# A change to a kernel

A Trainium2 kernel in raw Bass. Each change is traced through the code before it is run; then its result is given, and at the end why.

## The inputs

The reference program's inputs, by name, type and shape:

~~~text
x: float32 [625, 512]
src: int32 [20000]
dst: int32 [20000]
edge_type_8: int32 [20000]
L0_gnn_W_self: float32 [512, 512]
L0_gnn_b_self: float32 [512]
L0_gnn_W_rel: float32 [16, 512, 512]
L0_gnn_b_rel: float32 [16, 512]
L0_ffn_router_w: float32 [8, 512]
L0_ffn_router_b: float32 [8]
L0_ffn_fc1_w: float32 [8, 2048, 512]
L0_ffn_fc1_b: float32 [8, 2048]
L0_ffn_fc2_w: float32 [8, 512, 1024]
L0_ffn_fc2_b: float32 [8, 512]
~~~

## The kernel

This version passes the check below. Parts that the changes do not touch are left out, as marked.

~~~python
from contextlib import ExitStack
import concourse.bass as bass
from concourse import mybir
F32 = mybir.dt.float32
F16 = mybir.dt.float16
I32 = mybir.dt.int32
U32 = mybir.dt.uint32
ACT = mybir.ActivationFunctionType
ALU = mybir.AluOpType
AX_X = mybir.AxisListType.X
P = 128
NODES = 625
D = 512
KD = D // P
NT = (NODES + P - 1) // P
PADDED = NT * P
LAST = NODES - (NT - 1) * P
EDGES = 20000
RELS = 8
EXPERTS = 8
HID = 1024
KH = HID // P
EP = 125
EC = EDGES // EP
EDGE_CHUNKS = (EDGES + NT * (P - 1)) // P
COLS_PER_REL = EC // RELS
COLS_PER_TILE = COLS_PER_REL // NT
RING = 20
HALF = RING // 2
SEG = 2 * COLS_PER_REL
TAIL = EDGE_CHUNKS - 4 * SEG
assert TAIL == 1 and SEG == 2 * RING
CH = 1024
REL_CHUNKS = 2
GNN_CHUNKS = REL_CHUNKS * (2 * RELS + 1)
SLOTS = 12
COUNTS = 400
RAW = 4
PASSES = (2 * NODES + EXPERTS * P) // P
BIAS2_BANKS = (2, 3, 4, 5, 7)
SX = 64.0
SW = 64.0
SH = 64.0
SA = 16.0
LN_EPS = 1e-5
def build(nc, x, src, dst, rel, gnn_w, b_self, b_rel, router_w, router_b, ffn_w, fc1_b, fc2_b, out):
    with ExitStack() as ctx:
        def sb(name, shape, dt):
            return ctx.enter_context(nc.sbuf_tensor(name, shape, dt))
        def sem(name):
            return ctx.enter_context(nc.semaphore(name))
        x_sb = sb("x_sb", [P, NT, D], F32)
        xT_hi = sb("xT_hi", [P, KD, PADDED], F16)
        xT_lo = sb("xT_lo", [P, KD, PADDED], F16)
        w_raw = sb("w_raw", [P, RAW, CH], F32)
        w_hi = sb("w_hi", [P, SLOTS, CH], F16)
        w_lo = sb("w_lo", [P, SLOTS, CH], F16)
        def self_sb(t):
            return (w_hi[:, KH + t, :] if t < 4 else w_lo[:, KH, :]).bitcast(F32)
        scratch = sb("scratch", [P, 2 * NT * 1024 + (RING + 1) * 1024 + 20 * 456 + (SEG + 1) * P], F16)
        cut = [0]
        def part(cols):
            cut[0] += cols
            return scratch[:, cut[0] - cols:cut[0]]
        rows_out = part(2 * NT * 1024).rearrange("p (q t c) -> p q t c", q=2, t=NT)
        gathered = part((RING + 1) * 1024).rearrange("p (s c) -> p s c", c=1024)
        sort_hot = part(20 * 456).rearrange("p (s c) -> p s c", c=456)
        countT = sort_hot[:, 0:3, :].rearrange("p s c -> p (s c)")[0:2 * RELS, 0:2 * PADDED].bitcast(F32)
        dest_hot = part((SEG + 1) * P).rearrange("p (s c) -> p s c", c=P)
        cut[0] = 2 * NT * 1024
        def edge_part(rows, dt):
            return part(2 * rows * EC).bitcast(dt).rearrange("p (n c) -> p n c", c=EC)
        edge_in = edge_part(3, I32)
        edge_t = edge_part(2, I32)
# ... lines 75 to 83 left out
        cut[0] = 0
        w_hi2 = part(SLOTS * CH).rearrange("p (s c) -> p s c", s=SLOTS)
        w_lo2 = part(SLOTS * CH).rearrange("p (s c) -> p s c", s=SLOTS)
        wset = ((w_hi, w_lo), (w_hi2, w_lo2))
        xr_hi = part(NT * D).rearrange("p (t n) -> p t n", t=NT)
        xr_lo = part(NT * D).rearrange("p (t n) -> p t n", t=NT)
        slot_hot = part(NT * P).rearrange("p (t n) -> p t n", t=NT)
        xg_hi = part(KD * P).rearrange("p (k n) -> p k n", k=KD)
        xg_lo = part(KD * P).rearrange("p (k n) -> p k n", k=KD)
        aT_hi = part(KH * P).rearrange("p (k n) -> p k n", k=KH)
        aT_lo = part(KH * P).rearrange("p (k n) -> p k n", k=KH)
        silu = part(2 * KH * P).bitcast(F32).rearrange("p (k n) -> p k n", k=KH)
        glu = part(2 * KH * P).bitcast(F32).rearrange("p (k n) -> p k n", k=KH)
        acc = part(2 * NT * D).bitcast(F32).rearrange("p (t n) -> p t n", t=NT)
        y_sb = part(2 * D).bitcast(F32)
        cwT = part(2 * PADDED).bitcast(F32)[0:EXPERTS, :]
        in_pass = part(2 * NT * EXPERTS * NT).bitcast(F32)\
            .rearrange("p (c e t) -> p c e t", c=NT, e=EXPERTS)
        xn = sb("xn", [P, 2, D], F32)
        b_rel_sb = sb("b_rel_sb", [2 * RELS, D], F32)
        rel_hot = sb("rel_hot", [P, 2, EDGE_CHUNKS, RELS], F16)
        count = sb("count", [P, NT, 2 * RELS], F32)
        b_self_row = w_lo[:, KH + 1, :].bitcast(F32)
        ident = sb("ident", [P, P], F32)
        zeros = sb("zeros", [P, D], F16)
        iota_f = sb("iota_f", [P, 176], F32)
        iota_h = sb("iota_h", [P, 176], F16)
        iota_i = sb("iota_i", [P, 176], I32)
        before = sb("before", [P, P], F32)
        ones = sb("ones", [P, EC], F32)
        stats = sb("stats", [P, NT, 6], F32)
        mv = sb("mv", [P, NT, 2], F32)
        rstd = sb("rstd", [P, NT], F32)
        std = sb("std", [P, NT], F32)
        packed = sb("packed", [P, 2, EC, 2], F16)
        packed_pair = packed[:, :, :, :].rearrange("p l c v -> p (l c v)").bitcast(F32)
        part_sum = sb("part_sum", [P, 2, NT], F32)
# ... lines 121 to 134 left out
        ring_idx = sb("ring_idx", [P, RING + 1], U32)
        rw_raw = sb("rw_raw", [P, KD * EXPERTS], F32)
        rw_hi = sb("rw_hi", [P, KD * EXPERTS], F16)
        rw_lo = sb("rw_lo", [P, KD * EXPERTS], F16)
        rb_row = sb("rb_row", [P, EXPERTS], F32)
        logits = sb("logits", [P, NT, EXPERTS], F32)
        top = sb("top", [P, NT, 8], F32)
        top_i = sb("top_i", [P, NT, 8], U32)
        top_if = sb("top_if", [P, NT, 8], F32)
        soft = sb("soft", [P, 4, NT], F32)
        valid = sb("valid", [P, NT], F32)
        hot1 = sb("hot1", [P, NT, EXPERTS], F32)
        hot2 = sb("hot2", [P, NT, EXPERTS], F32)
        mask = sb("mask", [P, NT, EXPERTS], F32)
        cum = sb("cum", [P, NT, EXPERTS], F32)
        pos = sb("pos", [P, NT, EXPERTS], F32)
        cw_a = sb("cw_a", [P, NT, EXPERTS], F32)
        cw = sb("cw", [P, NT, EXPERTS], F32)
        np_f = sb("np_f", [P, EXPERTS], F32)
        np_i = sb("np_i", [P, EXPERTS], I32)
        end_f = sb("end_f", [P, EXPERTS], F32)
        first_f = sb("first_f", [P, EXPERTS], F32)
        plan_i = sb("plan_i", [1, EXPERTS, 2], I32)
        y_row = sb("y_row", [P, 2, NT], F32)
        y_idx = sb("y_idx", [P, 2, NT], U32)
        b1 = sb("b1", [P, EXPERTS * 2 * KH], F32)
        b1_s = sb("b1_s", [P, EXPERTS * 2 * KH], F32)
        b2 = sb("b2", [EXPERTS, D], F32)
        ps = ctx.enter_context(nc.psum_tensor("ps", [P, 8, 512], F32))
        ps_flat = ps[:, :, :].rearrange("p b n -> p (b n)")
        rows_dram = nc.dram_tensor("rows_dram", [2 * RELS * PADDED, 2 * D], F16, kind="Internal").ap()
        y_dram = nc.dram_tensor("y_dram", [(PASSES + NT - 1) * P, D], F32, kind="Internal").ap()
        rows_by_rel = rows_dram.rearrange("(r t p) c -> p r t c", p=P, t=NT)
        s_x = sem("x_loaded")
        s_xpad = sem("x_pad_zeroed")
        s_edges = sem("edges_loaded")
        s_small = sem("small_loaded")
        s_raw = [sem(f"w_raw_loaded{s}") for s in range(RAW)]
        s_const = sem("consts_ready")
        s_pool = sem("pool_chain")
        s_dve = sem("dve_chain")
        s_var = sem("var_ready")
# ... lines 177 to 205 left out
        s_gnn = sem("gnn_out_ready")
        s_lg = sem("logits_ready")
        s_dif = sem("top_diff_ready")
        s_exp = sem("top_exp_ready")
        s_cw = sem("cw_ready")
        s_cwt = sem("cw_transposed")
        s_cwc = sem("cwT_copied")
        s_b2 = sem("bias2_summed")
        s_acc = sem("acc_started")
        s_cum = sem("expert_counts_ready")
        s_epre = sem("expert_prefix_done")
        s_plan = sem("passes_planned")
        s_xrh = sem("xr_hi_ready")
        s_xrl = sem("xr_lo_ready")
        s_slot = sem("slot_hot_ready")
        s_disp = sem("tokens_brought")
        s_xgh = sem("xg_hi_ready")
        s_xgl = sem("xg_lo_ready")
        s_fc1 = sem("fc1_group_done")
        s_silu = sem("silu_ready")
        s_glu = sem("glu_ready")
        s_ahi = sem("a_hi_ready")
        s_alo = sem("a_lo_ready")
        s_fc2 = sem("fc2_done")
        s_y = sem("y_ready")
        s_yst = sem("y_stored")
        s_yfree = sem("y_free")
        s_turn = sem("turn")
        s_yzero = sem("y_dram_zeroed")
        s_ygat = [sem(f"y_gathered{t}") for t in range(NT)]
        s_done = sem("tile_done")
# ... lines 237 to 241 left out
        def pairs(eng, expert):
            with eng.Fori(0, EXPERTS // 2 - 1) as i:
                expert(2 * i, 0, False)
                expert(2 * i + 1, 1, False)
            expert(EXPERTS - 2, 0, False)
            expert(EXPERTS - 1, 1, True)
        def plan_of(kind, e):
            _, (first, count) = nc.values_load_multi_w_load_instructions(
                plan_i[0:1, bass.ds(e, 1), :].rearrange("p e n -> p (e n)"), engines=[kind],
                min_val=0, max_val=PASSES - 1)
            return first, count
        def passes(eng, kind, e, do):
            first, count = plan_of(kind, e)
            do(e, 0, first, True)
            with eng.If(count > 1):
                with eng.Fori(1, NT) as c:
                    with eng.If(count > c):
                        do(e, c, first + c, False)
        @block.sync
        def _(sp):
            for n, a in enumerate((src, dst, rel)):
                sp.dma_start(edge_in[0:EP, n, :], a.rearrange("(p c) -> p c", c=EC)).then_inc(s_edges, 16)
            sp.dma_start(x_sb[:, 0:NT - 1, :],
# ... lines 265 to 268 left out
            def load_gnn(chunk, slot):
                sp.dma_start(w_raw[:, slot, :], gnn_w[bass.ds(chunk, 1), :, :].rearrange("a p c -> p (a c)"))\
                    .then_inc(s_raw[slot], 16)
            load_gnn(0, 0)
# ... lines 273 to 284 left out
            def relation(r, q):
                sp.wait_ge(s_wlo, 2 * r + 2)
                load_gnn(2 * r + 2, 2 * (1 - q))
                load_gnn(2 * r + 3, 2 * (1 - q) + 1)
                sp.wait_ge(s_rlo, NT * (r + 1))
                sp.dma_start(rows_by_rel[:, bass.ds(r, 1), :, :].rearrange("p r t c -> p (r t) c"),
                             rows_out[:, q, :, :]).then_inc(s_store[q], 16)
# ... lines 292 to 311 left out
        def _(pool):
            links = [0]
            def link(ins):
                links[0] += 1
                ins.then_inc(s_pool, 1)
                pool.wait_ge(s_pool, links[0])
            link(pool.memset(ident[:, :], 0.0))
            pool.affine_select(out=ident[:, :], in_=ident[:, :], compare_op=ALU.not_equal, fill=1.0, base=0,
# ... lines 320 to 324 left out
            link(pool.tensor_copy(iota_f[:, :], iota_i[:, :]))
            pool.tensor_copy(iota_h[:, :], iota_f[:, :]).then_inc(s_const, 1)
            pool.memset(zeros[:, :], 0.0).then_inc(s_const, 1)
            pool.memset(ones[:, :], 1.0).then_inc(s_const, 1)
# ... lines 329 to 331 left out
            def gather(l, slot):
                pool.indirect_dma_start(gathered[:, slot, :], None, rows_dram[0:(l + 1) * RELS * PADDED, :],
                                        bass.IndirectOffsetOnAxis(ap=ring_idx[:, slot:slot + 1], axis=0))\
                    .then_inc(s_gat[slot], 16)
            def gather_half(l, a, h, batch, summed):
                if summed is not None:
                    pool.wait_ge(s_seg, summed)
                    pool.sem_inc(s_idx, 1)
                at = l * EDGE_CHUNKS + RING * a + HALF * h
                pool.tensor_copy(ring_idx[:, HALF * h:HALF * h + HALF],
                                 row_idx[:, :, :].rearrange("p l c -> p (l c)")[:, bass.ds(at, HALF)])\
                    .then_inc(s_idx, 1)
                pool.wait_ge(s_idx, batch)
                pool.sem_inc(s_pool, 1)
                for s in range(HALF * h, HALF * h + HALF):
                    gather(l, s)
            turns = EDGE_CHUNKS // RING
            for l in range(2):
# ... lines 350 to 353 left out
                for h in range(2):
                    gather_half(l, 0, h, base + (h + 1) * (1 + l), None if l == 0 else
                                EDGE_CHUNKS - TAIL - RING + HALF * (h + 1))
                first = base + 2 * (1 + l)
# ... lines 358 to 362 left out
                    pool.wait_ge(s_seg, EDGE_CHUNKS)
                pool.tensor_copy(ring_idx[:, RING:RING + 1],
                                 row_idx[:, l, EDGE_CHUNKS - 1:EDGE_CHUNKS]).then_inc(s_idx, 1)
                pool.wait_ge(s_idx, first + 4 * (turns - 1) + 1)
                gather(l, RING)
            for n in range(KH, SLOTS):
                pool.wait_ge(s_whi, GNN_CHUNKS + n + 1)
                pool.tensor_scalar(w_raw[:, n % RAW, :], w_raw[:, n % RAW, :], SW, None, ALU.mult)\
                    .then_inc(s_scaled, 1)
                pool.wait_ge(s_scaled, n - KH + 1)
                pool.tensor_tensor(w_lo[:, n, :], w_raw[:, n % RAW, :], w_hi[:, n, :], ALU.subtract)\
                    .then_inc(s_wlo, 1)
            pool.wait_ge(s_yzero, 32)
            pool.wait_ge(s_plan, 1)
            pool.sem_inc(s_yfree, 1)
            def expert(e, parity, last):
                def one(e, c, q, main):
                    pool.wait_ge(s_y, q + 2)
                    pool.sem_inc(s_pool, 1)
                    pool.dma_start(y_dram[bass.ds(q * P, P), :], y_sb).then_inc(s_yst, 16)
                    pool.wait_ge(s_yst, 16 * q + 16)
                    pool.sem_inc(s_yfree, 1)
                passes(pool, mybir.EngineType.Pool, e, one)
            pairs(pool, expert)
            pool.wait_ge(s_wlo, GNN_CHUNKS + EXPERTS * SLOTS)
            for t in range(NT):
                for n in range(2):
                    if t == RAW and n == 0:
                        pool.wait_ge(s_done, 1)
                    pool.indirect_dma_start(w_raw[:, t % RAW, n * D:(n + 1) * D], None, y_dram[0:PASSES * P, :],
                                            bass.IndirectOffsetOnAxis(ap=y_idx[:, n, t:t + 1], axis=0))\
                        .then_inc(s_ygat[t], 16)
        @block.scalar
        def _(act):
            def split_hi(slot, raw, loaded, to=w_hi):
                act.wait_ge(s_raw[raw], loaded)
                act.activation(to[:, slot, :], w_raw[:, raw, :], ACT.Copy, scale=SW).then_inc(s_whi, 1)
            def layer_norm_part(n):
                act.wait_ge(s_var, n + 1)
                act.activation(std[:, :], rstd[:, :], ACT.Sqrt).then_inc(s_std, 1)
                for t in range(NT):
                    act.wait_ge(s_xT, NT * n + t + 1)
                    act.activation(xT_hi[:, :, t * P:(t + 1) * P],
                                   ps[:, 5 + t % 2, :].rearrange("p (k m) -> p k m", k=KD),
                                   ACT.Copy, scale=SX).then_inc(s_xhi, 1)
                    if n == 1:
                        act.activation(xr_hi[:, t, :], xn[:, t % 2, :], ACT.Copy, scale=SX).then_inc(s_xrh, 1)
            layer_norm_part(0)
            split_hi(0, 0, 16)
            split_hi(1, 1, 16)
            act.wait_ge(s_small, 16 * 5)
            act.activation(rw_hi[:, :], rw_raw[:, :], ACT.Copy, scale=SW).then_inc(s_rwh, 1)
            def relation(r, q, i):
                for t in range(NT):
                    if t >= NT - 2:
                        slot = 2 * (1 - q) + t - (NT - 2)
                        if t == NT - 2 and not (isinstance(r, int) and r == 0):
                            act.wait_ge(s_tr, NT * r)
                        split_hi(slot, slot, 16 * (i + 1) + 16 * q)
                    act.wait_ge(s_tr, NT * r + t + 1)
                    if t == 0 and not (isinstance(i, int) and i == 0):
                        act.wait_ge(s_store[q], 16 * i)
                    act.activation(rows_out[:, q, t, 0:D], ps[:, 5 + (q + t) % 2, :], ACT.Copy,
                                   scale=SH / (SX * SW)).then_inc(s_rhi, 1)
            relation(0, 0, 0)
# ... lines 428 to 431 left out
            for t in range(NT):
                act.wait_ge(s_tr, 2 * RELS * NT + t + 1)
                act.activation(self_sb(t), ps[:, 5 + t % 2, :], ACT.Copy, scale=1.0 / (SX * SW))\
                    .then_inc(s_self, 1)
            def split_ffn(e, n, parity):
                used = GNN_CHUNKS // RAW + (1 if n % RAW < GNN_CHUNKS % RAW else 0)
                split_hi(n, n % RAW, 48 * e + 16 * (n // RAW + used + 1), wset[parity][0])
            for j in range(KH):
                split_ffn(0, j, 0)
            layer_norm_part(1)
            for j in range(KH, SLOTS):
                split_ffn(0, j, 0)
            act.wait_ge(s_dif, 1)
            act.activation(soft[:, 1, :], soft[:, 0, :], ACT.Exp).then_inc(s_exp, 1)
            act.wait_ge(s_plan, 1)
            act.sem_inc(s_y, 1)
            def expert(e, parity, last):
                def one(e, c, q, main):
                    split = main and not last
                    act.wait_ge(s_disp, q + 2)
                    act.activation(xg_hi[:, :, :], ps[:, 0, :].rearrange("p (k n) -> p k n", k=KD), ACT.Copy)\
                        .then_inc(s_xgh, 1)
                    for g, chunks in enumerate((range(7), range(7, 11))):
                        for n in chunks if split else ():
                            split_ffn(e + 1, n, 1 - parity)
                        act.wait_ge(s_fc1, 2 * q + g + 1)
                        act.sem_inc(s_turn, 1)
                        for j in range(4 * g, 4 * g + 4):
                            act.activation(silu[:, j, :], ps[:, 2 + 2 * g, (j % 4) * P:(j % 4 + 1) * P], ACT.Silu,
                                           bias=b1[:, bass.ds(2 * KH * e + j, 1)], scale=1.0 / (SX * SW))\
                                .then_inc(s_silu, 1)
                        act.wait_ge(s_glu, 2 * q + g + 1)
                        act.activation(aT_hi[:, 4 * g:4 * g + 4, :], glu[:, 4 * g:4 * g + 4, :], ACT.Copy,
                                       scale=SA / (SX * SW)).then_inc(s_ahi, 1)
                    if split:
                        split_ffn(e + 1, SLOTS - 1, 1 - parity)
                    act.wait_ge(s_yfree, q + 1)
                    act.wait_ge(s_fc2, q + 1)
                    act.activation(y_sb, ps[:, 6, :], ACT.Copy, scale=1.0 / (SA * SW)).then_inc(s_y, 1)
                passes(act, mybir.EngineType.Activation, e, one)
            pairs(act, expert)
        @block.vector
        def _(dve):
            links = [0]
            def link(ins):
                links[0] += 1
                ins.then_inc(s_dve, 1)
                dve.wait_ge(s_dve, links[0])
            def split_lo(slot, raw, hi_count, hi=w_hi, lo=w_lo):
                dve.wait_ge(s_whi, hi_count)
                dve.scalar_tensor_tensor(out=lo[:, slot, :], in0=w_raw[:, raw, :], scalar=SW,
                                         in1=hi[:, slot, :], op0=ALU.mult, op1=ALU.subtract)\
                    .then_inc(s_wlo, 1)
            def layer_norm_part(n):
                for t in range(NT):
# ... lines 487 to 497 left out
                def normalise(t):
                    if t >= 2:
                        dve.wait_ge(s_xT, NT * n + t - 1)
                        if n == 1:
                            dve.wait_ge(s_xrl, t - 1)
                    dve.tensor_scalar(xn[:, t % 2, :], x_sb[:, t, :], mv[:, t, 0:1], rstd[:, t:t + 1],
                                      ALU.subtract, ALU.mult).then_inc(s_xn, 1)
                def low(t):
                    dve.wait_ge(s_xhi, NT * n + t + 1)
                    dve.scalar_tensor_tensor(
                        out=xT_lo[:, :, t * P:(t + 1) * P],
                        in0=ps[:, 5 + t % 2, :].rearrange("p (k m) -> p k m", k=KD), scalar=SX,
                        in1=xT_hi[:, :, t * P:(t + 1) * P], op0=ALU.mult, op1=ALU.subtract)\
                        .then_inc(s_xlo, 1)
                    if n == 1:
                        dve.wait_ge(s_xrh, t + 1)
                        dve.scalar_tensor_tensor(out=xr_lo[:, t, :], in0=xn[:, t % 2, :], scalar=SX,
                                                 in1=xr_hi[:, t, :], op0=ALU.mult, op1=ALU.subtract)\
                            .then_inc(s_xrl, 1)
# ... lines 517 to 525 left out
            E = slice(0, EP)
# ... lines 527 to 584 left out
            def sort_hots(r, t, first):
                if not first:
                    dve.wait_ge(s_sorted, COLS_PER_REL * r + COLS_PER_TILE * (t + 1) - COLS_PER_REL)
                for u in range(COLS_PER_TILE):
                    s = COLS_PER_TILE * t + u
                    col = bass.ds(COLS_PER_REL * r + s, 1)
                    dve.tensor_scalar(sort_hot[E, s, 0:P], iota_h[E, 0:P], pos_lo[E, col], None, ALU.is_equal)
                    dve.tensor_scalar(sort_hot[E, s, P:P + 2 * EDGE_CHUNKS].bitcast(F32), iota_f[E, 0:EDGE_CHUNKS],
                                      pos_hi[E, col], packed_pair[E, col], ALU.is_equal, ALU.mult)\
                        .then_inc(s_hot, 1)
            def dest_hots(l, j, slots):
                for n, s in enumerate(slots):
                    dve.tensor_scalar(dest_hot[:, s, :], iota_h[:, 0:P], dest_f[:, l, bass.ds(j + n, 1)], None,
                                      ALU.is_equal).then_inc(s_dhot, 1)
            def relation(r, q, first, second):
                for t in range(NT):
# ... lines 601 to 689 left out
            for e in range(EXPERTS):
                dve.scalar_tensor_tensor(out=hot1[:, :, e], in0=top_if[:, :, 0], scalar=float(e),
                                         in1=valid[:, :], op0=ALU.is_equal, op1=ALU.mult)
                ins = dve.scalar_tensor_tensor(out=hot2[:, :, e], in0=top_if[:, :, 1], scalar=float(e),
                                               in1=valid[:, :], op0=ALU.is_equal, op1=ALU.mult)
            link(ins)
            link(dve.tensor_tensor(mask[:, :, :], hot1[:, :, :], hot2[:, :, :], ALU.add))
            link(dve.tensor_copy(cum[:, 0, :], mask[:, 0, :]))
            for t in range(1, NT):
                link(dve.tensor_tensor(cum[:, t, :], cum[:, t - 1, :], mask[:, t, :], ALU.add))
            dve.sem_inc(s_cum, 1)
            dve.wait_ge(s_exp, 1)
            link(dve.tensor_scalar(soft[:, 0, :], soft[:, 1, :], 1.0, None, ALU.add))
            link(dve.reciprocal(soft[:, 2, :], soft[:, 0, :]))
            link(dve.tensor_tensor(soft[:, 3, :], soft[:, 1, :], soft[:, 2, :], ALU.mult))
            def by_tile(a):
                return a.rearrange("p (t a) -> p t a", a=1).to_broadcast([P, NT, EXPERTS])
            def by_expert(a):
                return a.rearrange("p (a e) -> p a e", a=1).to_broadcast([P, NT, EXPERTS])
            dve.tensor_tensor(cw_a[:, :, :], hot1[:, :, :], by_tile(soft[:, 2, :]), ALU.mult)
            link(dve.tensor_tensor(cw[:, :, :], hot2[:, :, :], by_tile(soft[:, 3, :]), ALU.mult))
            dve.tensor_tensor(cw[:, :, :], cw[:, :, :], cw_a[:, :, :], ALU.add).then_inc(s_cw, 1)
            dve.wait_ge(s_epre, 1)
            early = ps[:, 7, 0:EXPERTS]
            total = ps[:, 7, 16:16 + EXPERTS]
            link(dve.tensor_scalar(np_f[:, :], total, float(P - 1), None, ALU.add))
            link(dve.tensor_copy(np_i[:, :], np_f[:, :]))
            link(dve.tensor_scalar(np_i[:, :], np_i[:, :], 7, None, ALU.logical_shift_right))
            link(dve.tensor_copy(end_f[:, :], np_i[:, :]))
            link(dve.tensor_scalar(np_f[:, :], end_f[:, :], 1.0, None, ALU.max))
            link(dve.tensor_tensor_scan(end_f[:, :], ones[:, 0:EXPERTS], np_f[:, :], 0.0, ALU.mult, ALU.add))
            dve.tensor_copy(plan_i[:, :, 1], np_f[0:1, :])
            link(dve.tensor_tensor(first_f[:, :], end_f[:, :], np_f[:, :], ALU.subtract))
            dve.tensor_copy(plan_i[:, :, 0], first_f[0:1, :])
            link(dve.tensor_tensor(pos[:, :, :], cum[:, :, :], mask[:, :, :], ALU.subtract))
            link(dve.tensor_tensor(pos[:, :, :], pos[:, :, :], by_expert(early), ALU.add))
            link(dve.scalar_tensor_tensor(out=cum[:, :, :], in0=pos[:, :, :], scalar=1.0, in1=mask[:, :, :],
                                          op0=ALU.add, op1=ALU.mult))
            for c in range(NT):
                ins = dve.tensor_scalar(in_pass[:, c, :, :], cum[:, :, :].rearrange("p t e -> p e t"),
                                        -1.0 - P * c, None, ALU.add)
            link(ins)
            dve.sem_inc(s_plan, 1)
            def rows_of_tokens():
                link(dve.tensor_scalar(np_f[:, :], first_f[:, :], float(P), None, ALU.mult))
                link(dve.tensor_tensor(pos[:, :, :], pos[:, :, :], by_expert(np_f[:, :]), ALU.add))
                link(dve.tensor_tensor(hot1[:, :, :], hot1[:, :, :], pos[:, :, :], ALU.mult))
                link(dve.tensor_tensor(hot2[:, :, :], hot2[:, :, :], pos[:, :, :], ALU.mult))
                dve.tensor_reduce(y_row[:, 0, :], hot1[:, :, :], AX_X, ALU.add)
                link(dve.tensor_reduce(y_row[:, 1, :], hot2[:, :, :], AX_X, ALU.add))
                link(dve.tensor_copy(y_idx[:, :, :], y_row[:, :, :]))
            def expert(e, parity, last):
                def one(e, c, q, main):
                    split = main and not last
                    dve.wait_ge(s_disp, q + 1)
                    for t in range(NT):
                        at = NT * EXPERTS * c + NT * e + t
                        ins = dve.tensor_scalar(
                            slot_hot[:, t, :], iota_h[:, 0:P],
                            in_pass[:, :, :, :].rearrange("p c e t -> p (c e t)")[:, bass.ds(at, 1)], None,
                            ALU.is_equal)
                    ins.then_inc(s_slot, 1)
                    dve.wait_ge(s_disp, q + 2)
                    dve.tensor_copy(xg_lo[:, :, :], ps[:, 1, :].rearrange("p (k n) -> p k n", k=KD))\
                        .then_inc(s_xgl, 1)
                    for g, chunks in enumerate((range(6), range(6, 11))):
                        for n in chunks if split else ():
                            split_next(e, n, parity)
                        for j in range(4 * g, 4 * g + 4):
                            dve.wait_ge(s_silu, KH * q + j + 1)
                            ins = dve.scalar_tensor_tensor(
                                out=glu[:, j, :], in0=ps[:, 3 + 2 * g, (j % 4) * P:(j % 4 + 1) * P],
                                scalar=b1_s[:, bass.ds(2 * KH * e + KH + j, 1)], in1=silu[:, j, :],
                                op0=ALU.add, op1=ALU.mult)
                        ins.then_inc(s_glu, 1)
                        dve.wait_ge(s_ahi, 2 * q + g + 1)
                        dve.scalar_tensor_tensor(out=aT_lo[:, 4 * g:4 * g + 4, :], in0=glu[:, 4 * g:4 * g + 4, :],
                                                 scalar=SA / (SX * SW), in1=aT_hi[:, 4 * g:4 * g + 4, :],
                                                 op0=ALU.mult, op1=ALU.subtract).then_inc(s_alo, 1)
                    if split:
                        split_next(e, SLOTS - 1, parity)
                passes(dve, mybir.EngineType.DVE, e, one)
            def split_next(e, n, parity):
                dve.wait_ge(s_wlo, SLOTS * e + (GNN_CHUNKS + SLOTS + n))
                split_lo(n, n % RAW, SLOTS * e + (GNN_CHUNKS + SLOTS + n + 1), *wset[1 - parity])
            rows_of_tokens()
            pairs(dve, expert)
            dve.wait_ge(s_cwt, 1)
            dve.tensor_copy(cwT[:, 0:4 * P], ps[0:EXPERTS, 0, :])
            dve.tensor_copy(cwT[:, 4 * P:], ps[0:EXPERTS, 1, 0:P]).then_inc(s_cwc, 1)
            for t in range(NT):
                dve.wait_ge(s_b2, t + 1)
                dve.tensor_tensor(acc[:, t, :], ps[:, BIAS2_BANKS[t], :], x_sb[:, t, :], ALU.add).then_inc(s_acc, 1)
            for t in range(NT):
                dve.wait_ge(s_acc, t + 1)
                dve.wait_ge(s_ygat[t], 32)
# ... lines 786 to 794 left out
        def _(pe):
            def product(to, lhs, rhs, terms, skip=False):
                n = 0
                for k in terms:
                    (lh, ll), (rh, rl) = lhs(k), rhs(k)
                    for a, b in ((lh, rh), (lh, rl), (ll, rh)):
                        ins = pe.matmul(to, a, b, start=(n == 0), stop=(n == 3 * len(terms) - 1))
                        n += 1
                return ins
            def layer_norm_part(n):
                for t in range(NT):
                    pe.wait_ge(s_xn, NT * n + t + 1)
                    if t >= 2:
                        pe.wait_ge(s_xlo, NT * n + t - 1)
                    for k in range(KD):
                        ins = pe.transpose(ps[:, 5 + t % 2, k * P:(k + 1) * P], xn[:, t % 2, k * P:(k + 1) * P],
                                           ident[:, :])
                    ins.then_inc(s_xT, 1)
# ... lines 813 to 819 left out
            pe.wait_ge(s_bank, 1)
            def sum_chunk(slot, hot, of, n_gathered, n_hot):
                pe.wait_ge(s_gat[slot], n_gathered)
                pe.wait_ge(s_dhot, n_hot)
                l, j, tile = of
                for part_at in range(2):
                    pe.matmul(ps_flat[:, bass.ds(tile * D, D)], dest_hot[:, hot, :],
                              gathered[:, slot, part_at * D:(part_at + 1) * D], start=False, stop=True,
                              skip_group_check=True)
                pe.matmul(ps_flat[:, bass.ds(tile * (2 * RELS) + (7 * 512 + COUNTS + RELS * l), RELS)],
                          dest_hot[:, hot, :], rel_hot[:, l, bass.ds(j, 1), :].rearrange("p a r -> p (a r)"),
                          start=False, stop=True, skip_group_check=True).then_inc(s_seg, 1)
            def tiles_of(l, j, n):
                _, tiles = nc.values_load_multi_w_load_instructions(
                    bank_i[0:1, l, bass.ds(j, n)], engines=[mybir.EngineType.PE], min_val=0, max_val=NT - 1)
                return [(l, j + u, tile) for u, tile in enumerate(tiles)]
            def relation(r, q, first, second, i=None):
                for t in range(NT):
# ... lines 838 to 844 left out
                    product(ps[:, 5 + (q + t) % 2, :],
                            lambda k: (xT_hi[:, k, t * P:(t + 1) * P], xT_lo[:, k, t * P:(t + 1) * P]),
                            lambda k: (w_hi[:, w(k), (k % 2) * D:(k % 2 + 1) * D],
                                       w_lo[:, w(k), (k % 2) * D:(k % 2 + 1) * D]),
                            range(KD)).then_inc(s_tr, 1)
                    for u in range(COLS_PER_TILE):
                        s = COLS_PER_TILE * t + u
# ... lines 852 to 878 left out
            for t in range(NT):
                if t < 2:
                    pe.wait_ge(s_rlo, 2 * RELS * NT)
                else:
                    pe.wait_ge(s_self, t - 1)
                product(ps[:, 5 + t % 2, :],
                        lambda k: (xT_hi[:, k, t * P:(t + 1) * P], xT_lo[:, k, t * P:(t + 1) * P]),
                        lambda k: (w_hi[:, k // 2, (k % 2) * D:(k % 2 + 1) * D],
                                   w_lo[:, k // 2, (k % 2) * D:(k % 2 + 1) * D]),
                        range(KD)).then_inc(s_tr, 1)
            turns = EDGE_CHUNKS // RING
            with pe.Fori(0, 4) as i:
                for g in range(0, SEG, 4):
                    for s, of in enumerate(tiles_of(1, SEG * i + g, 4), g):
                        sum_chunk(s % RING, s, of, 32 * i + 16 * (turns + s // RING + 1),
                                  SEG * i + (EDGE_CHUNKS + s + 1))
# ... lines 895 to 897 left out
            for t in range(NT):
                to = ps[0:2 * RELS, 5, t * P:(t + 1) * P] if t < 4 else ps[0:2 * RELS, 6, 0:P]
                ins = pe.transpose(to, count[:, t, :], ident[:, :])
            ins.then_inc(s_cntt, 1)
            pe.wait_ge(s_cntc, 1)
# ... lines 903 to 911 left out
            for t in range(NT):
                ins = product(ps[:, 7, t * EXPERTS:(t + 1) * EXPERTS],
                              lambda k: (xT_hi[:, k, t * P:(t + 1) * P], xT_lo[:, k, t * P:(t + 1) * P]),
                              lambda k: (rw_hi[:, k * EXPERTS:(k + 1) * EXPERTS],
                                         rw_lo[:, k * EXPERTS:(k + 1) * EXPERTS]),
                              range(KD))
            ins.then_inc(s_lg, 1)
            pe.wait_ge(s_cum, 1)
            pe.matmul(ps[:, 7, 0:EXPERTS], before[:, :], cum[:, NT - 1, :], start=True, stop=True)
            pe.matmul(ps[:, 7, 16:16 + EXPERTS], ones[:, 0:P], cum[:, NT - 1, :], start=True, stop=True)\
                .then_inc(s_epre, 1)
            pe.wait_ge(s_xrl, NT)
            pe.wait_ge(s_plan, 1)
            pe.sem_inc(s_disp, 1)
            def expert(e, parity):
                wh, wl = wset[parity]
                def one(e, c, q, main):
                    pe.wait_ge(s_slot, q + 1)
                    for n, rows in enumerate((xr_hi, xr_lo)):
                        for k in range(KD):
                            for t in range(NT):
                                ins = pe.matmul(ps[:, n, k * P:(k + 1) * P], rows[:, t, k * P:(k + 1) * P],
                                                slot_hot[:, t, :], start=(t == 0), stop=(t == NT - 1))
                    ins.then_inc(s_disp, 1)
                    pe.wait_ge(s_xgh, q + 1)
                    pe.wait_ge(s_xgl, q + 1)
                    for j in range(KH):
                        if main:
                            pe.wait_ge(s_wlo, SLOTS * e + (GNN_CHUNKS + j + 1))
                        for half_at in range(2):
                            ins = product(
                                ps[:, 2 + 2 * (j // 4) + half_at, (j % 4) * P:(j % 4 + 1) * P],
                                lambda k: tuple(w[:, j, (2 * k + half_at) * P:(2 * k + half_at + 1) * P]
                                                for w in (wh, wl)),
                                lambda k: (xg_hi[:, k, :], xg_lo[:, k, :]), range(KD))
                        if j % 4 == 3:
                            ins.then_inc(s_fc1, 1)
                    pe.wait_ge(s_y, q + 1)
                    for k in range(KH):
                        if k % 4 == 0:
                            pe.wait_ge(s_alo, 2 * q + k // 4 + 1)
                        if main and k % 2 == 0:
                            pe.wait_ge(s_wlo, SLOTS * e + (GNN_CHUNKS + KH + k // 2 + 1))
                        w_h, w_l = (w[:, KH + k // 2, (k % 2) * D:(k % 2 + 1) * D] for w in (wh, wl))
                        for n, (a, b) in enumerate(((aT_hi, w_h), (aT_hi, w_l), (aT_lo, w_h))):
                            ins = pe.matmul(ps[:, 6, :], a[:, k, :], b, start=(k == 0 and n == 0),
                                            stop=(k == KH - 1 and n == 2))
                    ins.then_inc(s_fc2, 1)
                passes(pe, mybir.EngineType.PE, e, one)
# ... lines 961 to 971 left out
def kernel(x, src, dst, edge_type_8, L0_gnn_W_self, L0_gnn_b_self, L0_gnn_W_rel, L0_gnn_b_rel,
# ... lines 973 to 978 left out
    gnn = gnn.reshape(GNN_CHUNKS, P, CH)
    fc1 = np.asarray(L0_ffn_fc1_w).reshape(EXPERTS, 2, KH, P, KD, P).transpose(0, 2, 5, 4, 1, 3)
    fc1 = fc1.reshape(EXPERTS, KH, P, CH)
    fc2 = np.asarray(L0_ffn_fc2_w).transpose(0, 2, 1).reshape(EXPERTS, 4, 2, P, D).transpose(0, 1, 3, 2, 4)
    fc2 = fc2.reshape(EXPERTS, 4, P, CH)
    named = {
        "x": x, "src": src, "dst": dst, "rel": edge_type_8, "gnn_w": gnn,
        "b_self": np.asarray(L0_gnn_b_self)[None], "b_rel": L0_gnn_b_rel,
        "router_w": np.asarray(L0_ffn_router_w).reshape(EXPERTS, KD, P).transpose(2, 1, 0).reshape(P, KD * EXPERTS),
        "router_b": np.asarray(L0_ffn_router_b)[None],
        "ffn_w": np.concatenate([fc1, fc2], axis=1).reshape(EXPERTS * SLOTS, P, CH),
# ... lines 990 to 994 left out
    for name, a in named.items():
        a = np.ascontiguousarray(a)
        arrays[f"in_{name}"] = a
        args.append(nc.dram_tensor(f"in_{name}", a.shape, mybir.dt.from_np(a.dtype), kind="ExternalInput").ap())
    args.append(nc.dram_tensor("out_x", (NODES, D), F32, kind="ExternalOutput").ap())
# ... lines 1000 to 1002 left out
~~~

## The check

Each version is built for the chip and then run in the instruction-level simulator with its race detector on. The run must end, and the outputs must be finite and agree with the reference within bounds. A version can fail by a data race, a semaphore race, a deadlock, NaN or inf, wrong values, a read of memory that it has not written, or a refusal by the build. The simulator fills memory that was never written with NaN and refuses most reads of bytes that still belong to an earlier tile. The race detector takes semaphore waits and drains, with what follows from them, as order. Queue order serves between TensorE's matmuls and transposes, except in the row-tile case below; on another engine it does not order a compute instruction's write after an earlier compute instruction's read, whatever the distance. It also counts as data races, when nothing orders them, two engines on one PSUM bank and 32-partition quadrant, reads included; two matmuls from different row tiles of one tiling mode into one bank and quadrant; and two Pool instructions in which different Q7 cores both read or both write the same 16 partitions, the cores being counted from each operand's start partition. A wait on an engine's compute instruction covers its earlier compute instructions. Most reads of SBUF or PSUM bytes last written under another tensor's name are refused, padding included.

## Change 1, to the kernel above

~~~diff
--- before.py
+++ after.py
@@ -36,6 +36,7 @@
 SLOTS = 12
 COUNTS = 400
 RAW = 4
+NA, NB, NC = 4, 6, 9
 PASSES = (2 * NODES + EXPERTS * P) // P
 BIAS2_BANKS = (2, 3, 4, 5, 7)
 SX = 64.0
@@ -97,9 +98,10 @@
         acc = part(2 * NT * D).bitcast(F32).rearrange("p (t n) -> p t n", t=NT)
         y_sb = part(2 * D).bitcast(F32)
         cwT = part(2 * PADDED).bitcast(F32)[0:EXPERTS, :]
-        in_pass = part(2 * NT * EXPERTS * NT).bitcast(F32)\
-            .rearrange("p (c e t) -> p c e t", c=NT, e=EXPERTS)
+        in_pass = part(2 * (NT + 1) * EXPERTS * NT).bitcast(F32)\
+            .rearrange("p (c e t) -> p c e t", c=NT + 1, e=EXPERTS)
         xn = sb("xn", [P, 2, D], F32)
+        main_hot = [xn[:, n, 0:NT * P // 2].bitcast(F16).rearrange("p (t n) -> p t n", t=NT) for n in range(2)]
         b_rel_sb = sb("b_rel_sb", [2 * RELS, D], F32)
         rel_hot = sb("rel_hot", [P, 2, EDGE_CHUNKS, RELS], F16)
         count = sb("count", [P, NT, 2 * RELS], F32)
@@ -155,6 +157,7 @@
         end_f = sb("end_f", [P, EXPERTS], F32)
         first_f = sb("first_f", [P, EXPERTS], F32)
         plan_i = sb("plan_i", [1, EXPERTS, 2], I32)
+        slot_column = sb("slot_column", [P, 2, NT], F32)
         y_row = sb("y_row", [P, 2, NT], F32)
         y_idx = sb("y_idx", [P, 2, NT], U32)
         b1 = sb("b1", [P, EXPERTS * 2 * KH], F32)
@@ -218,6 +221,10 @@
         s_xrh = sem("xr_hi_ready")
         s_xrl = sem("xr_lo_ready")
         s_slot = sem("slot_hot_ready")
+        s_mslot = sem("main_hot_ready")
+        s_mcol = sem("main_columns_copied")
+        s_col = sem("columns_copied")
+        s_disph = sem("tokens_hi_brought")
         s_disp = sem("tokens_brought")
         s_xgh = sem("xg_hi_ready")
         s_xgl = sem("xg_lo_ready")
@@ -375,8 +382,24 @@
             pool.wait_ge(s_yzero, 32)
             pool.wait_ge(s_plan, 1)
             pool.sem_inc(s_yfree, 1)
+            def slots(to, c, e, n, s_column, s_made, made):
+                pool.tensor_copy(slot_column[:, n, :],
+                                 in_pass.rearrange("p c e t -> p (c e t)")
+                                 [:, bass.ds(NT * EXPERTS * c + NT * e, NT)]).then_inc(s_column, 1)
+                pool.wait_ge(s_column, made)
+                pool.sem_inc(s_pool, 1)
+                for t in range(NT):
+                    ins = pool.tensor_scalar(to[:, t, :], iota_h[:, 0:P], slot_column[:, n, t:t + 1],
+                                             None, ALU.is_equal)
+                ins.then_inc(s_made, 1)
             def expert(e, parity, last):
                 def one(e, c, q, main):
+                    pool.wait_ge(s_disp, q + 2)
+                    pool.sem_inc(s_pool, 1)
+                    if main and not last:
+                        slots(main_hot[1 - parity], 0, e + 1, 0, s_mcol, s_mslot, e + 1)
+                    slots(slot_hot, c + 1, e, 1, s_col, s_slot, q + 1)
+                    pool.wait_ge(s_slot, q + 1)
                     pool.wait_ge(s_y, q + 2)
                     pool.sem_inc(s_pool, 1)
                     pool.dma_start(y_dram[bass.ds(q * P, P), :], y_sb).then_inc(s_yst, 16)
@@ -448,10 +471,13 @@
             def expert(e, parity, last):
                 def one(e, c, q, main):
                     split = main and not last
-                    act.wait_ge(s_disp, q + 2)
+                    act.wait_ge(s_disph, q + 1)
                     act.activation(xg_hi[:, :, :], ps[:, 0, :].rearrange("p (k n) -> p k n", k=KD), ACT.Copy)\
                         .then_inc(s_xgh, 1)
-                    for g, chunks in enumerate((range(7), range(7, 11))):
+                    act.wait_ge(s_disp, q + 2)
+                    act.activation(xg_lo[:, :, :], ps[:, 1, :].rearrange("p (k n) -> p k n", k=KD), ACT.Copy)\
+                        .then_inc(s_xgl, 1)
+                    for g, chunks in enumerate((range(NA), range(NA, NB))):
                         for n in chunks if split else ():
                             split_ffn(e + 1, n, 1 - parity)
                         act.wait_ge(s_fc1, 2 * q + g + 1)
@@ -463,11 +489,13 @@
                         act.wait_ge(s_glu, 2 * q + g + 1)
                         act.activation(aT_hi[:, 4 * g:4 * g + 4, :], glu[:, 4 * g:4 * g + 4, :], ACT.Copy,
                                        scale=SA / (SX * SW)).then_inc(s_ahi, 1)
-                    if split:
-                        split_ffn(e + 1, SLOTS - 1, 1 - parity)
+                    for n in range(NB, NC if split else 0):
+                        split_ffn(e + 1, n, 1 - parity)
                     act.wait_ge(s_yfree, q + 1)
                     act.wait_ge(s_fc2, q + 1)
                     act.activation(y_sb, ps[:, 6, :], ACT.Copy, scale=1.0 / (SA * SW)).then_inc(s_y, 1)
+                    for n in range(NC, SLOTS if split else 0):
+                        split_ffn(e + 1, n, 1 - parity)
                 passes(act, mybir.EngineType.Activation, e, one)
             pairs(act, expert)
         @block.vector
@@ -725,11 +753,15 @@
             link(dve.tensor_tensor(pos[:, :, :], pos[:, :, :], by_expert(early), ALU.add))
             link(dve.scalar_tensor_tensor(out=cum[:, :, :], in0=pos[:, :, :], scalar=1.0, in1=mask[:, :, :],
                                           op0=ALU.add, op1=ALU.mult))
-            for c in range(NT):
+            for c in range(NT + 1):
                 ins = dve.tensor_scalar(in_pass[:, c, :, :], cum[:, :, :].rearrange("p t e -> p e t"),
                                         -1.0 - P * c, None, ALU.add)
             link(ins)
             dve.sem_inc(s_plan, 1)
+            for t in range(NT):
+                ins = dve.tensor_scalar(main_hot[0][:, t, :], iota_h[:, 0:P], in_pass[:, 0, 0, t:t + 1], None,
+                                        ALU.is_equal)
+            ins.then_inc(s_mslot, 1)
             def rows_of_tokens():
                 link(dve.tensor_scalar(np_f[:, :], first_f[:, :], float(P), None, ALU.mult))
                 link(dve.tensor_tensor(pos[:, :, :], pos[:, :, :], by_expert(np_f[:, :]), ALU.add))
@@ -741,18 +773,7 @@
             def expert(e, parity, last):
                 def one(e, c, q, main):
                     split = main and not last
-                    dve.wait_ge(s_disp, q + 1)
-                    for t in range(NT):
-                        at = NT * EXPERTS * c + NT * e + t
-                        ins = dve.tensor_scalar(
-                            slot_hot[:, t, :], iota_h[:, 0:P],
-                            in_pass[:, :, :, :].rearrange("p c e t -> p (c e t)")[:, bass.ds(at, 1)], None,
-                            ALU.is_equal)
-                    ins.then_inc(s_slot, 1)
-                    dve.wait_ge(s_disp, q + 2)
-                    dve.tensor_copy(xg_lo[:, :, :], ps[:, 1, :].rearrange("p (k n) -> p k n", k=KD))\
-                        .then_inc(s_xgl, 1)
-                    for g, chunks in enumerate((range(6), range(6, 11))):
+                    for g, chunks in enumerate((range(NA), range(NA, NB))):
                         for n in chunks if split else ():
                             split_next(e, n, parity)
                         for j in range(4 * g, 4 * g + 4):
@@ -766,8 +787,8 @@
                         dve.scalar_tensor_tensor(out=aT_lo[:, 4 * g:4 * g + 4, :], in0=glu[:, 4 * g:4 * g + 4, :],
                                                  scalar=SA / (SX * SW), in1=aT_hi[:, 4 * g:4 * g + 4, :],
                                                  op0=ALU.mult, op1=ALU.subtract).then_inc(s_alo, 1)
-                    if split:
-                        split_next(e, SLOTS - 1, parity)
+                    for n in range(NB, SLOTS if split else 0):
+                        split_next(e, n, parity)
                 passes(dve, mybir.EngineType.DVE, e, one)
             def split_next(e, n, parity):
                 dve.wait_ge(s_wlo, SLOTS * e + (GNN_CHUNKS + SLOTS + n))
@@ -926,13 +947,17 @@
             def expert(e, parity):
                 wh, wl = wset[parity]
                 def one(e, c, q, main):
-                    pe.wait_ge(s_slot, q + 1)
+                    if main:
+                        pe.wait_ge(s_mslot, e + 1)
+                    else:
+                        pe.wait_ge(s_slot, q)
+                    hot = main_hot[parity] if main else slot_hot
                     for n, rows in enumerate((xr_hi, xr_lo)):
                         for k in range(KD):
                             for t in range(NT):
                                 ins = pe.matmul(ps[:, n, k * P:(k + 1) * P], rows[:, t, k * P:(k + 1) * P],
-                                                slot_hot[:, t, :], start=(t == 0), stop=(t == NT - 1))
-                    ins.then_inc(s_disp, 1)
+                                                hot[:, t, :], start=(t == 0), stop=(t == NT - 1))
+                        ins.then_inc(s_disp if n else s_disph, 1)
                     pe.wait_ge(s_xgh, q + 1)
                     pe.wait_ge(s_xgl, q + 1)
                     for j in range(KH):
~~~

### Trace

1. Hunks in order.
 - Constants `NA, NB, NC = 4, 6, 9`.
 - `in_pass` grows from NT to NT+1 blocks inside `scratch`. `main_hot[0..1]` are F16 views of `xn`.
 - New `slot_column`, 40 bytes a partition. New semaphores `s_mslot`, `s_mcol`, `s_col`, `s_disph`.
 - Pool gains `slots`, which makes `main_hot` for e+1 and `slot_hot` for c+1.
 - ACT reads bank 0 after `s_disph`, takes over the `xg_lo` copy of bank 1, and spreads its splits 4/2/3/3.
 - DVE fills NT+1 blocks and `main_hot[0]`, and loses its `s_disp` waits, `slot_hot` writes and `xg_lo` copy. Its splits go 4/2/6.
 - PE waits on `s_mslot` or `s_slot` and signals per bank.

2. Does `in_pass` still fit? EC=160, COLS_PER_REL=20, SEG=40. `scratch` holds 10240+21504+9120+5248 = 46112 columns. The parts add up to 24576 (second weights), 29696 (xr), 30336 (`slot_hot`), 31360 (xg), 33408 (aT), 37504 (silu, glu), 42624 (acc), 43648 (`y_sb`), 44928 (`cwT`), and then 480 for `in_pass`: 45408. It fits. The new 80 columns lie in old `dest_hot` slots; PE read those before the matmul that raises `s_epre`, and DVE fills `in_pass` after `dve.wait_ge(s_epre, 1)`. It is all one tensor, `scratch`.

3. `main_hot` shape: `xn[:, n, 0:320]` of F32 becomes 640 F16, split as t=5, n=128. The row has 512 F32, so it fits, and the bytes keep the name `xn`.

4. Who still reads `xn` when DVE writes `main_hot[0]`? Row 0 last held tile t=4 of layer norm part 1. PE's transpose precedes `s_xT`, then ACT's `s_xhi`, on which `low(4)` waits. ACT's `xr_hi` read is closed by `dve.wait_ge(s_xrh, t + 1)`. DVE's own `xr_lo` read of the row is not ordered by its queue, but the many `link` waits on later DVE instructions cover it. Row 1 is written first by Pool after `pool.wait_ge(s_disp, q + 2)`; PE did `pe.wait_ge(s_xrl, NT)` before any `s_disp`, so those readers are done too. Left-out lines (parts of layer_norm_part, DVE's ending) could use `xn` elsewhere; nothing printed does.

5. First fill: `link(ins)` closes the `in_pass` writes before the five DVE instructions read `in_pass[:, 0, 0, t:t+1]`. The last raises `s_mslot` to 1, and the completion wait covers the four before it. PE expert 0 waits for 1.

6. `s_mslot` trips. In the main pass of e=0, Pool waits `s_disp` ≥ 2 (PE's initial 1 plus pass 0), makes `main_hot[1]`, and `s_mslot` becomes 2; PE expert 1 waits for 2. At e=3 Pool writes `main_hot[0]` for e=4; its last reader, expert 2's main dispatch, lies before the PE instruction just waited on. At e=7 `last` suppresses it: total 8, expert 7 waited for 8. Can DVE's and Pool's increments swap? No: Pool's first follows `s_disp`, which PE reached only after `s_mslot` ≥ 1.

7. `s_slot` trips. Pool pass q writes `slot_hot` for c+1 and brings `s_slot` to q+1. PE pass q with c>0 waits `s_slot` ≥ q, made by pass q-1 of the same expert for block c. Passes run without gaps, since `np_f` is at least 1 and first is the prefix sum. Pool overwrites at pass q only after `s_disp` ≥ q+2, so PE's pass q has read it. The largest block asked for is c+1 = 5, present in NT+1 = 6. The largest offset, 40·5+5·7+5 = 240, equals the row.

8. `slot_column`: the copy raises `s_mcol` to e+1 or `s_col` to q+1, and Pool waits for exactly that. The next copy into row 0 or 1 must follow the earlier tensor_scalar reads; `pool.wait_ge(s_slot, q + 1)` comes after both groups and covers them. The Trainium skill's GPSIMD page says consecutive Pool instructions are not a barrier between cores; here every operand starts at partition 0, so each core consumes its own partitions, and waits exist anyway. The operands are SBUF only, so Pool's lack of a PSUM port is not touched. The skill does not say whether Pool's tensor_scalar takes an F32 pointer scalar with `is_equal`; the ordinary elementwise form leaves that a small risk.

9. Bank order: after PE's eighth group's predecessor half (n=0, bank 0) it raises `s_disph`. More exactly, n=0 covers four k groups of five matmuls, all in bank 0, and the last of the twenty increments. ACT then reads bank 0 while PE writes bank 1: different banks. After `s_disp` q+2 ACT reads bank 1. PE starts fc1 in banks 2 to 5 only after `s_xgh` and `s_xgl`, and the next dispatch comes after these, so banks 0 and 1 are free. First dispatch into banks 0 and 1: the removed `s_slot` wait on DVE is replaced by a DVE increment, `s_mslot`, at a similar later point than the GNN reads.

10. `xg_hi`, `xg_lo` rewritten at q+1: both ACT waits are on PE matmuls later than fc1 of q, so those reads are covered.

11. The removed DVE wait is the sharpest question: `split_next` now starts with no `s_disp` wait and overwrites `w_lo` of `wset[1 - parity]`, which PE read for expert e-1. `split_lo` does `dve.wait_ge(s_whi, hi_count)`, with hi_count = 12e+34+12+n+1. That increment comes from ACT's split of chunk n for e+1, issued after `act.wait_ge(s_disp, q + 2)`, a PE instruction behind all of expert e-1. The order follows through. For e=0 the same chain covers `rows_out` and `gathered` bytes under `w_lo2`.

12. DVE's `glu` writes after its own `aT_lo` reads of the previous pass: s_alo, then PE fc2, then fc1 of q+1, then ACT's silu, then `dve.wait_ge(s_silu, ...)`. Covered. `aT_lo` against PE's fc2 reads closes by the same chain.

13. Deadlock by the new split places, with four raw slots. ACT splits 0-3; DVE lows 0-3, freeing the raw slots. After group 0 both handle 4 and 5. ACT's 6-8 need lows 2, 3, 4: all done without ACT's later work. DVE finishes both `s_alo` before low 6, so fc2 and `y_sb` are not held. ACT's 9-11 need lows 5, 6, 7, and DVE's 9-11 wait for ACT's. Pool reaches `s_y` after slot work that depends only on `s_disp`. `s_yfree` ≥ q+1 comes from pass q-1. No cycle. SP's loading lines are left out; loads gated by lows fit this order.

14. End: Pool waits `s_wlo` for all chunks, raised by DVE after `rows_of_tokens`, so `y_idx` is ready. PE's `s_xgl` waits free banks 0 and 1 for the `cwT` stage.

15. No fault is found. The riskiest access is DVE's early `w_lo` overwrite, closed by `dve.wait_ge(s_whi, hi_count)` behind ACT's `s_disp` wait. Residual doubt: unseen uses of `xn` and Pool's operand rules. The forecast is a pass.

Verdict before the run: it passes the check (chance of passing: 85 in 100).

### Result

The version passed the check.

## Why change 1 passed

A near version failed with a data race:

~~~text
RaceCondition: Single-core race (core 0)
WRITE(slot_column) without proper synchronization with prior op READ(slot_column) which is Pool instruction #501, but this WRITE is only synchronized with Pool instructions through #500.
Prior Instruction I-951 :  PL TensorScalarPtr out=[dt.float16@scratch_set+29696:[[46112, 128], [1, 128]]] in=[dt.float16@iota_h_set:[[176, 128], [1, 128]], dt.float32@slot_column_set+5:[[10, 128], [1, 1]]] op0=AluOpType.is_equal reverse0=False op1=AluOpType.bypass reverse1=False apply_transpose=False is_tensor_scalar_addr=False is_scalar_tensor_tensor=False is_tensor_tensor_scan=False negate_second_output=False 
[cut]
~~~

From that version to this one:

~~~diff
--- before.py
+++ after.py
@@ -383,5 +383,5 @@
             pool.wait_ge(s_plan, 1)
             pool.sem_inc(s_yfree, 1)
-            def slots(to, c, e, n, s_column, made):
+            def slots(to, c, e, n, s_column, s_made, made):
                 pool.tensor_copy(slot_column[:, n, :],
                                  in_pass.rearrange("p c e t -> p (c e t)")
@@ -392,5 +392,5 @@
                     ins = pool.tensor_scalar(to[:, t, :], iota_h[:, 0:P], slot_column[:, n, t:t + 1],
                                              None, ALU.is_equal)
-                return ins
+                ins.then_inc(s_made, 1)
             def expert(e, parity, last):
                 def one(e, c, q, main):
@@ -398,6 +398,7 @@
                     pool.sem_inc(s_pool, 1)
                     if main and not last:
-                        slots(main_hot[1 - parity], 0, e + 1, 0, s_mcol, e + 1).then_inc(s_mslot, 1)
-                    slots(slot_hot, c + 1, e, 1, s_col, q + 1).then_inc(s_slot, 1)
+                        slots(main_hot[1 - parity], 0, e + 1, 0, s_mcol, s_mslot, e + 1)
+                    slots(slot_hot, c + 1, e, 1, s_col, s_slot, q + 1)
+                    pool.wait_ge(s_slot, q + 1)
                     pool.wait_ge(s_y, q + 2)
                     pool.sem_inc(s_pool, 1)
~~~

The easiest break is Pool's reuse of `slot_column[:, 1, :]`. Each pass copies five columns into row 1, five `tensor_scalar` instructions read them, and the next pass's copy overwrites them. By the check's stated rule, Pool's queue does not order a write after an earlier read, so some wait must cover the reads.

PE does not supply one in general. It waits on `s_slot` only when `main` is false; a following main pass waits on `s_mslot`, raised before these reads, so its `s_disp` brings no order for them back to Pool. For row 1, `pool.wait_ge(s_column, made)` covers the copy and what came before it, not the five reads that follow. In a main pass that also fills `main_hot`, the wait on the row 0 copy covers the previous pass's row 1 reads before row 1 is rewritten. The last expert's main pass makes no row 0 copy, so there no printed wait of the near version covers them. The line that closes it is `pool.wait_ge(s_slot, q + 1)`: the fifth read raises `s_slot`, and a wait on an engine's compute instruction covers its earlier compute instructions.

The near version lacks that wait. Its message names a WRITE of `slot_column` against the READ in Pool instruction #501, ordered only through #500. The reader takes `slot_column_set+5` (row 1, t=0) and writes `scratch_set+29696`, where `slot_hot` begins. #500 is likely row 1's copy, and the WRITE likely the next pass's; the message names neither. The chip is not run.

The trace in hindsight. Step 8 decided it: it asks what orders the next copy after the earlier reads and quotes `pool.wait_ge(s_slot, q + 1)`, the line missing from the near version. The final step names a different riskiest access, the `w_lo` overwrite, whose chain through `s_whi` and ACT's `s_disp` wait also holds. One detail of step 11 is false: `rows_out` fills columns 0 to 10239 of `scratch`, under `w_hi2`, while `w_lo2` begins at 12288 and lies over `gathered` bytes. Its conclusion holds, since ACT's writes of `w_hi2` also follow the `s_disp` wait. The recount agrees: 46112 columns, 45408 used, `s_mslot` total 8, block end 240. The result settles step 8's doubt on the build and simulator accepting Pool's `is_equal` with an F32 pointer scalar. Step 13 rested partly on left-out SP loads, and step 4 on left-out uses of `xn`; the pass shows neither failing in that run.

To carry over. When work that rewrites a small buffer each pass moves to Pool, check that a wait that covers the last reader (on it or on a later compute instruction of its engine), or an explicit drain, precedes the next write on every path, including passes where the other engine never waits for that result.
